# MoE expert loop: load thresholds for the short paths, filler for the skipped slot block, earlier one-hot tiles and w2 peaks

A Trainium2 kernel in raw Bass, reviewed for correctness before it was run.

## The reference

~~~python
import numpy as np
import jax
import jax.numpy as jnp
def _softmax(x, axis=-1):
    return jax.nn.softmax(x, axis=axis)
def _gelu(x):
    return jax.nn.gelu(x, approximate=True)
def _silu(x):
    return jax.nn.silu(x)
def _sigmoid(x):
    return jax.nn.sigmoid(x)
def _layernorm(x, axis=-1, eps=1e-05):
    m = jnp.mean(x, axis=axis, keepdims=True)
    v = jnp.var(x, axis=axis, keepdims=True)
    return (x - m) / jnp.sqrt(v + eps)
def _scatter_add(tgt, idx, src, axis=0):
    return tgt.at[idx].add(src)
def _segment_sum(src, seg, n):
    return jax.ops.segment_sum(src, seg, n)
kernel_name = 'mk_flamingo_gated_d1_seqx_r4_ab3ac4'
def setup_inputs(seed: int=0):
    np.random.seed(seed)
    _w = jnp.asarray
    def _rec_inputs():
        import jax
        import jax.numpy as jnp
        _rk = jax.random.key(seed)
        x = -7.109e-05 + 0.9999 * jax.random.normal(jax.random.fold_in(_rk, 1), (4, 512, 512), jnp.float32)
        _lenS = 512 - jax.random.randint(jax.random.fold_in(_rk, 7), (4,), 0, max(1, 512 // 4) + 1, jnp.int32)
        _lenS2 = 512 - jax.random.randint(jax.random.fold_in(_rk, 8), (4,), 0, max(1, 512 // 4) + 1, jnp.int32)
        _ctx_2048P = jax.random.normal(jax.random.fold_in(_rk, 11), (4, 16, 512), jnp.float32)
        _ctx_2048c = jax.random.dirichlet(jax.random.fold_in(_rk, 511), 0.3 * jnp.ones((16,), jnp.float32), (4, 512))
        _ctx_2048t = jnp.einsum('bsk,bkd->bsd', _ctx_2048c, _ctx_2048P)
        _ctx_2048t = _ctx_2048t * jax.lax.rsqrt(jnp.mean(jnp.square(_ctx_2048t)) + 1e-12) * 0.953939
        ctx_2048 = -3.05549e-07 + 0.0199987 * (_ctx_2048t + 0.3 * jax.random.normal(jax.random.fold_in(_rk, 611), (4, 512, 512), jnp.float32))
        _g = jax.random.normal(jax.random.fold_in(_rk, 9001), (2, 1), jnp.float32)
        _g = jnp.sign(_g) * jnp.maximum(jnp.abs(_g), 1.0) + (_g == 0) * 1.0
        g_xattn = _g[0]
        g_ffn = _g[1]
        return (x, ctx_2048, g_xattn, g_ffn)
    x, ctx_2048, g_xattn, g_ffn = _rec_inputs()
    def _L0_xattn_setup():
        import jax, jax.numpy as jnp
        import numpy as np
        FP8_MAX = 448.0
        ACT_EPS = 0.0001
        W_EPS = 1e-06
        BLK = 128
        def quant_dequant_act_1x128(x):
            E, M, K = x.shape
            xb = x.reshape(E, M, K // BLK, BLK)
            amax = jnp.max(jnp.abs(xb), axis=-1, keepdims=True)
            safe = jnp.maximum(amax, ACT_EPS)
            q = (xb * (FP8_MAX / safe)).astype(jnp.float8_e4m3fn)
            return (q.astype(jnp.float32) * (safe / FP8_MAX)).reshape(E, M, K)
        def quant_dequant_weight_128x128(w):
            E, N, K = w.shape
            wb = w.reshape(E, N // BLK, BLK, K // BLK, BLK)
            amax = jnp.max(jnp.abs(wb), axis=(2, 4), keepdims=True)
            safe = jnp.maximum(amax, W_EPS)
            q = (wb * (FP8_MAX / safe)).astype(jnp.float8_e4m3fn)
            return (q.astype(jnp.float32) * (safe / FP8_MAX)).reshape(E, N, K)
        key = jax.random.key(seed)
        kx, kw = jax.random.split(key)
        E, M, K, N = (8, 1024, 512, 512)
        x = jax.random.normal(kx, (E, M, K), dtype=jnp.float32)
        weight = jax.random.normal(kw, (E, N, K), dtype=jnp.float32) * 0.02
        return {'x': x, 'weight': weight}
    _L0_xattn_all = _L0_xattn_setup()
    _L0_xattn_in = {k: v for k, v in _L0_xattn_all.items() if k in ()}
    del _L0_xattn_all
    def _L0_ffn_setup():
        import jax, jax.numpy as jnp
        import numpy as np
        import math
        D_MODEL = 512
        D_FF = 2048
        NUM_EXPERTS = 8
        TOP_K = 2
        CAPACITY_FACTOR = 1.25
        BATCH, SEQ = (4, 512)
        def _moe_forward(x, Wg, w1, w2):
            B, T, d = x.shape
            S = B * T
            E, K = (NUM_EXPERTS, TOP_K)
            C = math.ceil(CAPACITY_FACTOR * S * K / E)
            xr = x.reshape(S, d)
            probs = jax.nn.softmax(xr @ Wg, axis=-1)
            gate_vals, expert_idx = jax.lax.top_k(probs, K)
            flat_e = expert_idx.reshape(-1)
            oh = jax.nn.one_hot(flat_e, E, dtype=jnp.int32)
            pos = jnp.sum((jnp.cumsum(oh, axis=0) - 1) * oh, axis=1)
            kept = pos < C
            i = jnp.arange(S * K)
            slot = i % K * S + i // K
            sentinel = S * K
            pos_w = jnp.where(kept, pos, C)
            dispatch_mask = jnp.full((E, C), sentinel, dtype=jnp.int32)
            dispatch_mask = dispatch_mask.at[flat_e, pos_w].set(slot.astype(jnp.int32), mode='drop')
            combine_weights = (gate_vals * kept.reshape(S, K)).T
            dispatched = xr[dispatch_mask.reshape(-1) % S].reshape(E, C, d)
            h = jax.nn.relu(jnp.einsum('ecd,edf->ecf', dispatched, w1))
            expert_out = jnp.einsum('ecf,efd->ecd', h, w2)
            rerouted = jnp.zeros((S * K + 1, d), dtype=expert_out.dtype)
            rerouted = rerouted.at[dispatch_mask.reshape(-1)].set(expert_out.reshape(-1, d))
            rerouted = rerouted[:-1].reshape(K, S, d)
            out = jnp.einsum('ks,ksm->sm', combine_weights, rerouted)
            return out.reshape(B, T, d)
        key = jax.random.key(seed)
        k1, k2, k3, k4 = jax.random.split(key, 4)
        x = jax.random.normal(k1, (BATCH, SEQ, D_MODEL), dtype=jnp.float32)
        Wg = jax.random.normal(k2, (D_MODEL, NUM_EXPERTS), dtype=jnp.float32) * 0.02
        w1 = jax.random.normal(k3, (NUM_EXPERTS, D_MODEL, D_FF), dtype=jnp.float32) * 0.02
        w2 = jax.random.normal(k4, (NUM_EXPERTS, D_FF, D_MODEL), dtype=jnp.float32) * 0.02
        return {'x': x, 'Wg': Wg, 'w1': w1, 'w2': w2}
    _L0_ffn_all = _L0_ffn_setup()
    _L0_ffn_in = {k: v for k, v in _L0_ffn_all.items() if k in ('Wg', 'w1', 'w2')}
    del _L0_ffn_all
    return {'x': x, 'ctx_2048': ctx_2048, 'g_xattn': g_xattn, 'g_ffn': g_ffn, 'L0_ffn_Wg': _L0_ffn_in['Wg'], 'L0_ffn_w1': _L0_ffn_in['w1'], 'L0_ffn_w2': _L0_ffn_in['w2']}
def reference(x, ctx_2048, g_xattn, g_ffn, L0_ffn_Wg, L0_ffn_w1, L0_ffn_w2):
    import jax
    import jax.numpy as jnp
    def _L0_xattn_ref(x, weight):
        import jax, jax.numpy as jnp
        import numpy as np
        FP8_MAX = 448.0
        ACT_EPS = 0.0001
        W_EPS = 1e-06
        BLK = 128
        def quant_dequant_act_1x128(x):
            E, M, K = x.shape
            xb = x.reshape(E, M, K // BLK, BLK)
            amax = jnp.max(jnp.abs(xb), axis=-1, keepdims=True)
            safe = jnp.maximum(amax, ACT_EPS)
            q = (xb * (FP8_MAX / safe)).astype(jnp.float8_e4m3fn)
            return (q.astype(jnp.float32) * (safe / FP8_MAX)).reshape(E, M, K)
        def quant_dequant_weight_128x128(w):
            E, N, K = w.shape
            wb = w.reshape(E, N // BLK, BLK, K // BLK, BLK)
            amax = jnp.max(jnp.abs(wb), axis=(2, 4), keepdims=True)
            safe = jnp.maximum(amax, W_EPS)
            q = (wb * (FP8_MAX / safe)).astype(jnp.float8_e4m3fn)
            return (q.astype(jnp.float32) * (safe / FP8_MAX)).reshape(E, N, K)
        xq = quant_dequant_act_1x128(x)
        wq = quant_dequant_weight_128x128(weight)
        return jnp.einsum('emk,enk->emn', xq, wq)
    def _L0_ffn_ref(x, Wg, w1, w2):
        import jax, jax.numpy as jnp
        import numpy as np
        import math
        D_MODEL = 512
        D_FF = 2048
        NUM_EXPERTS = 8
        TOP_K = 2
        CAPACITY_FACTOR = 1.25
        BATCH, SEQ = (4, 512)
        def _moe_forward(x, Wg, w1, w2):
            B, T, d = x.shape
            S = B * T
            E, K = (NUM_EXPERTS, TOP_K)
            C = math.ceil(CAPACITY_FACTOR * S * K / E)
            xr = x.reshape(S, d)
            probs = jax.nn.softmax(xr @ Wg, axis=-1)
            gate_vals, expert_idx = jax.lax.top_k(probs, K)
            flat_e = expert_idx.reshape(-1)
            oh = jax.nn.one_hot(flat_e, E, dtype=jnp.int32)
            pos = jnp.sum((jnp.cumsum(oh, axis=0) - 1) * oh, axis=1)
            kept = pos < C
            i = jnp.arange(S * K)
            slot = i % K * S + i // K
            sentinel = S * K
            pos_w = jnp.where(kept, pos, C)
            dispatch_mask = jnp.full((E, C), sentinel, dtype=jnp.int32)
            dispatch_mask = dispatch_mask.at[flat_e, pos_w].set(slot.astype(jnp.int32), mode='drop')
            combine_weights = (gate_vals * kept.reshape(S, K)).T
            dispatched = xr[dispatch_mask.reshape(-1) % S].reshape(E, C, d)
            h = jax.nn.relu(jnp.einsum('ecd,edf->ecf', dispatched, w1))
            expert_out = jnp.einsum('ecf,efd->ecd', h, w2)
            rerouted = jnp.zeros((S * K + 1, d), dtype=expert_out.dtype)
            rerouted = rerouted.at[dispatch_mask.reshape(-1)].set(expert_out.reshape(-1, d))
            rerouted = rerouted[:-1].reshape(K, S, d)
            out = jnp.einsum('ks,ksm->sm', combine_weights, rerouted)
            return out.reshape(B, T, d)
        return _moe_forward(x, Wg, w1, w2)
    x = x + jnp.tanh(g_xattn[0]) * _L0_xattn_ref(_layernorm(x, axis=-1), ctx_2048)
    x = x + jnp.tanh(g_ffn[0]) * _L0_ffn_ref(_layernorm(x, axis=-1), L0_ffn_Wg, L0_ffn_w1, L0_ffn_w2)
    return x
_drawn_inputs = setup_inputs
def setup_inputs(seed=0):
    import zlib
    import numpy as np
    out = dict(_drawn_inputs(seed))
    spreads = {}
    factors = {}
    for name, (base, spread) in spreads.items():
        noise = np.random.default_rng([zlib.crc32(name.encode()), seed]).standard_normal(out[name].shape)
        drawn = base * np.exp(spread * noise) if base else spread * noise
        out[name] = jnp.asarray(drawn.astype(out[name].dtype))
    for name, factor in factors.items():
        out[name] = (out[name] * factor).astype(out[name].dtype)
    return out
~~~

## The kernel before

This version passed the check below.

Parts that the change does not touch are left out, as marked.

~~~python
from contextlib import ExitStack
import concourse.bass as bass
from concourse import mybir
F32 = mybir.dt.float32
F16 = mybir.dt.float16
I32 = mybir.dt.int32
ALU = mybir.AluOpType
ACT = mybir.ActivationFunctionType
X = mybir.AxisListType.X
P = 128
B, T, D = 4, 512, 512
E, F = 8, 2048
S = B * T
C = 640
MT = T // P
NT = S // P
KD = D // P
NF = F // P
NS = C // P
WIDE = 512
FULL = WIDE // P
REST = C - WIDE
EPS = 1e-5
FP8_MAX = 448.0
ACT_EPS, W_EPS = 1e-4, 1e-6
EXPONENT = 0x7F800000
TOP_MANTISSA = 0x00400000
SNAP = 2.0 ** 20
SNAP_MIN = 1.5 * 2.0 ** 14
W_TOP = 32.0
W_LEAST = 2.0 ** -100
GATE_SCALE = 2.0 ** 14
SKIP = 4096.0
def need(eng, sem, value):
    if not isinstance(value, int) or value > 0:
        eng.wait_ge(sem, value)
def alone(eng, sem):
    eng.sem_inc(sem, 1)
class Chain:
    def __init__(self, eng, sem, base, steps):
        self.eng, self.sem, self.base, self.steps, self.n = eng, sem, base, steps, 0
    def step(self, ins):
        ins.then_inc(self.sem, 1)
        self.n += 1
        self.eng.wait_ge(self.sem, self.base + self.n)
    def end(self):
        assert self.n == self.steps, (self.n, self.steps)
def build(nc, x, ctx_in, g_xattn, g_ffn, wg, w1, w2, out, xsplit):
    with ExitStack() as stack:
        def sb(name, shape, dt):
            return stack.enter_context(nc.sbuf_tensor(name, shape, dt))
        def ps(name, shape, dt):
            return stack.enter_context(nc.psum_tensor(name, shape, dt))
        def sem(name):
            return stack.enter_context(nc.semaphore(name))
# ... lines 56 to 66 left out
        KB = 256
# ... lines 68 to 75 left out
        acc = cut(92, 10).rearrange("p (s d) -> p s d", s=NS)
        x_all = cut(0, 32).rearrange("p (i d) -> p i d", i=NT)
        xq = cut(32, 8)
        snap = cut(40, 8)
# ... lines 80 to 85 left out
        logits, prob, chosen, count_a, count_b, pos = (
            cut(96, 3)[:, j * NT * E:(j + 1) * NT * E].rearrange("p (i e) -> p i e", i=NT) for j in range(6))
        ident32 = cut(99, 1)[:, 0:P]
        ident16 = sb("ident16", [P, P], F16)
        before = sb("before", [P, P], F16)
        ones16 = sb("ones16", [P, P], F16)
        lower_e = sb("lower_e", [P, E, E], F32)
        slot_iota = sb("slot_iota", [P, C], F16)
# ... lines 94 to 117 left out
        c_up = sb("c_up", [P, MT * KD], F32)
        chosen16 = sb("chosen16", [P, NT, E], F16)
        loads = sb("loads", [P, E], I32)
        row_a = sb("row_a", [P, NT], F32)
        slots = sb("slots", [P, E, NT], F32)
        marks = sb("marks", [P, E, NT, 3], F16)
        slot_now = sb("slot_now", [P, NT], F32)
        marks_now = sb("marks_now", [P, NT, 3], F16)
        onehot = sb("onehot", [P, 2, C], F16)
        found = sb("found", [P, NS, 3], F32)
# ... lines 128 to 139 left out
        w_unscale = sb("w_unscale", [P, 2], F32)
        above = cut(32, 4).rearrange("p (i e f) -> p i e f", i=NT, e=E)
        equal = cut(36, 4).rearrange("p (i e f) -> p i e f", i=NT, e=E)
        mm1 = [ps(f"mm1_{i}", [P, 2, 512], F32) for i in range(2)]
        mm2 = [ps(f"mm2_{i}", [P, D], F32) for i in range(2)]
        marks_ps = ps("marks_ps", [P, 512], F32)
        xT_ps = ps("xT_ps", [P, 2 * KD, P], F16)
        def products(f):
            return mm1[f % 2][:, :, :].rearrange("p c h -> p (c h)")[:, 0:C]
        turn = [mm1[k // 2][:, k % 2, :] for k in range(KD)]
        prod = [mm2[0][:, :], mm2[1][:, :], xT_ps[:, :, :].rearrange("p j t -> p (j t)").bitcast(F32), marks_ps[:, :]]
        xT_banks = [xT_ps, mm2[0][:, :].bitcast(F16).rearrange("p (j t) -> p j t", j=2 * KD)]
        logit_ps = marks_ps[:, 0:MT * E].rearrange("p (m e) -> p m e", m=MT)
        within_ps = marks_ps[:, 0:NT * E].rearrange("p (i e) -> p i e", i=NT)
        total_ps = mm1[0][:, 0, 0:NT * E].rearrange("p (i e) -> p i e", i=NT)
        found_ps = marks_ps[:, 0:NS * 3].rearrange("p (s c) -> p s c", s=NS)
        names = """x_first x_rest ctx_landed consts_in w1_in0 w1_in1 w1_in2 w1_in3 w2_in0 w2_in1
# ... lines 157 to 161 left out
        peak1_in peak1_out peak2_in peak2_out scale1_ready scale2_ready scaling
        peaked now_ready w1_hi w1_lo w2_hi w2_lo mm1_done hidden_hi hidden_done mm2_done combined
        turned_slots xT_ready""".split()
        q = {n: sem(n) for n in names}
# ... lines 166 to 171 left out
        FIND_STEPS, SCALE_STEPS = 3, 3
        WF = NF // KD
        block = stack.enter_context(nc.Block())
        @block.sync
        def _(sp):
            sp.dma_start(x_all[:, 0:MT, :], x_t[:, 0:MT, :]).then_inc(q["x_first"], 16)
            sp.dma_start(cq.rearrange("p (m d) -> p m d", m=MT), ctx_t[0]).then_inc(q["ctx_landed"], 16)
            sp.dma_start(x_all[:, MT:NT, :], x_t[:, MT:NT, :]).then_inc(q["x_rest"], 16)
            def load_w1(e, after):
                for k in range(KD):
                    if after is not None:
                        sp.wait_ge(q["w1_lo"], after + k + 1)
                    sp.dma_start(w1_stage[:, k, :], w1_t[e, :, k, :]).then_inc(w1_in[k], 16)
            def load_w2(e, after):
                for k in range(KD):
                    if after is not None:
                        sp.wait_ge(q["w2_lo"], after + WF * (k + 1))
                    sp.dma_start(w2_stage[:, WF * k:WF * (k + 1), :],
# ... lines 190 to 193 left out
            def store(b):
# ... lines 195 to 197 left out
                sp.wait_ge(q["split_out"], 16 * b + 16)
                sp.sem_inc(q["split_free"], 1)
            load_w1(0, None)
            load_w2(0, None)
            sp.sem_inc(q["split_free"], 1)
            load_context(1)
            with nc.sync.Fori(1, B - 1) as b:
                load_context(b + 1)
                store(b - 1)
            store(B - 2)
            store(B - 1)
            with nc.sync.Fori(0, E - 1) as e:
                load_w1(e + 1, e * KD)
                load_w2(e + 1, e * NF)
        @block.gpsimd
        def _(pool):
            pool.dma_start(wg_sb[:, :, :], wg_t).then_inc(q["consts_in"], 16)
            pool.dma_start(gains[:, 0:1], g_xattn.unsqueeze(0).broadcast_to([P, 1])).then_inc(q["consts_in"], 16)
            pool.dma_start(gains[:, 1:2], g_ffn.unsqueeze(0).broadcast_to([P, 1])).then_inc(q["consts_in"], 16)
            for t, v in ((ident32, 0.0), (ident16, 0.0), (before, 0.0), (ones16, 1.0), (lower_e, 0.0)):
                last = nc.gpsimd.memset(t[:], v)
            last.then_inc(q["const_base"], 1)
            pool.wait_ge(q["const_base"], 1)
            for t in (ident32, ident16):
                nc.gpsimd.affine_select(out=t[:, :], in_=t[:, :], compare_op=ALU.not_equal, fill=1.0, base=0,
                                        pattern=[[-1, P]], channel_multiplier=1)
            nc.gpsimd.affine_select(out=before[:, :], in_=before[:, :], compare_op=ALU.is_ge, fill=1.0, base=0,
                                    pattern=[[-1, P]], channel_multiplier=1)
            nc.gpsimd.affine_select(out=lower_e[:, :, :], in_=lower_e[:, :, :], compare_op=ALU.is_ge, fill=1.0,
                                    base=0, pattern=[[-1, E], [1, E]], channel_multiplier=0)
            nc.gpsimd.iota(slot_iota[:, :], [[1, C]], base=0, channel_multiplier=0,
                           allow_small_or_imprecise_dtypes=True)
            nc.gpsimd.iota(marks[:, :, :, 0], [[0, E], [P, NT]], base=1, channel_multiplier=1,
                           allow_small_or_imprecise_dtypes=True).then_inc(q["consts"], 1)
            def context_peaks(b):
                pool.wait_ge(q["ctop"], b + 1)
                alone(pool, q["pool_passed"])
                nc.gpsimd.partition_all_reduce(c_all[:, :], c_top[:, :], P,
                                               bass.bass_isa.ReduceOp.max).then_inc(q["ctop_all"], 1)
            def low_rows(b):
                pool.wait_ge(q["xn_hi"], b + 1)
                alone(pool, q["pool_passed"])
                nc.gpsimd.tensor_tensor(xn_split[:, :, 1, :], xn[:, :, :], xn_split[:, :, 0, :],
                                        ALU.subtract).then_inc(q["split_ready"], 1)
            context_peaks(0)
            context_peaks(1)
            with nc.gpsimd.Fori(1, B - 1) as b:
                context_peaks(b + 1)
                low_rows(b - 1)
            def weight_peak(j, n):
                pool.wait_ge(q[f"peak{j + 1}_in"], n + 1)
                alone(pool, q["pool_passed"])
                nc.gpsimd.partition_all_reduce(peak_all[:, j:j + 1], peak[:, j:j + 1], P,
                                               bass.bass_isa.ReduceOp.max).then_inc(q[f"peak{j + 1}_out"], 1)
            def gather_x(n):
                pool.wait_ge(q["idx_ready"], n + 1)
                alone(pool, q["pool_passed"])
                for s in range(NS):
                    pool.indirect_dma_start(
                        x_slots[:, s, :], None, xsplit,
                        bass.IndirectOffsetOnAxis(ap=row_next[:, s:s + 1], axis=0)).then_inc(x_got[s], 16)
            def gather_acc():
                for s in range(NS):
                    pool.indirect_dma_start(
                        acc[:, s, :], None, out_rows,
                        bass.IndirectOffsetOnAxis(ap=row_next[:, s:s + 1], axis=0)).then_inc(acc_got[s], 16)
            def scatter(e, s):
                pool.wait_ge(q["combined"], e * NS + s + 2)
                alone(pool, q["pool_passed"])
                pool.indirect_dma_start(
                    out_rows, bass.IndirectOffsetOnAxis(ap=back_now[:, s:s + 1], axis=0), acc[:, s, :], None,
                    bounds_check=S - 1, oob_is_err=False).then_inc(rows_back[s], 16)
            low_rows(B - 2)
            weight_peak(0, 0)
            low_rows(B - 1)
            pool.wait_ge(q["rows_out"], 16 * B)
            pool.wait_ge(q["split_out"], 16 * B)
            gather_x(0)
            gather_acc()
            weight_peak(1, 0)
            with nc.gpsimd.Fori(0, E - 1) as e:
                weight_peak(0, e + 1)
                gather_x(e + 1)
                for s in range(NS - 1):
                    scatter(e, s)
                weight_peak(1, e + 1)
                scatter(e, NS - 1)
                for s in range(NS):
                    pool.wait_ge(rows_back[s], 16 * e + 16)
                    alone(pool, q["pool_passed"])
                gather_acc()
            for s in range(NS):
                scatter(E - 1, s)
            for s in range(NS):
                pool.wait_ge(rows_back[s], 16 * E)
        @block.tensor
        def _(pe):
            def turn_inputs(b):
                pe.wait_ge(q["cq_ready"], b + 1)
                for k in range(KD):
                    for m in range(MT):
                        mm = pe.transpose(turn[k][:, m * P:(m + 1) * P], cq[:, (m * KD + k) * P:(m * KD + k + 1) * P],
                                          ident32[:, :])
                    mm.then_inc(q["cT_turned"], 1)
                pe.wait_ge(q["xq_ready"], b + 1)
                for k in range(KD):
                    pe.wait_ge(q["cqT_ready"], b * KD + k + 1)
                    for m in range(MT):
                        mm = pe.transpose(turn[k][:, m * P:(m + 1) * P], xq[:, (m * KD + k) * P:(m * KD + k + 1) * P],
                                          ident32[:, :])
                    mm.then_inc(q["xT_turned"], 1)
                pe.wait_ge(q["xqT_ready"], b * KD + KD)
            def attend(b, logits):
                for m in range(MT):
                    need(pe, q["prod_read"], (b - 1) * MT + m + 1)
                    if m == MT - 1:
                        need(pe, q["logits_read"], logits)
                    for k in range(KD):
                        mm = pe.matmul(prod[m], xqT[:, k, m * P:(m + 1) * P], cqT[:, k, :],
                                       start=(k == 0), stop=(k == KD - 1))
                    mm.then_inc(q["prod_done"], 1)
            def router(b, logits=None):
                pe.wait_ge(q["xn_ready"], b + 1)
                for k in range(KD):
                    for m in range(MT):
                        mm = pe.transpose(turn[k][:, m * P:(m + 1) * P], xn[:, m, k * P:(k + 1) * P], ident32[:, :])
                    mm.then_inc(q["xnT_turned"], 1)
                pe.wait_ge(q["xnT_ready"], b * KD + KD)
                if logits is not None:
                    pe.wait_ge(q["logits_read"], logits)
                for m in range(MT):
                    for k in range(KD):
                        mm = pe.matmul(logit_ps[:, m, :], xnT[:, k, m * P:(m + 1) * P], wg_sb[:, k, :],
                                       start=(k == 0), stop=(k == KD - 1))
                mm.then_inc(q["logits_done"], 1)
            pe.wait_ge(q["consts"], 1)
            turn_inputs(0)
            attend(0, 0)
            pe.wait_ge(q["consts_in"], 48)
            with nc.tensor.Fori(1, B - 1) as b:
                turn_inputs(b)
                router(b - 1)
                attend(b, b)
            turn_inputs(B - 1)
            attend(B - 1, B - 2)
            pe.wait_ge(q["prod_read"], B * MT)
            router(B - 2)
            router(B - 1, B - 1)
            pe.wait_ge(q["chosen_ready"], 1)
            flat = chosen16[:, :, :].rearrange("p i e -> p (i e)")
            pe.matmul(marks_ps[:, 0:NT * E], before[:, :], flat, start=True, stop=True)
            pe.matmul(mm1[0][:, 0, 0:NT * E], ones16[:, :], flat, start=True, stop=True).then_inc(q["counts_done"], 1)
            def find(n, i):
                if i == 0:
                    pe.wait_ge(q["found_read"], n + 1)
                pe.wait_ge(q["onehot_ready"], n * NT + i + 1)
                for s in range(NS):
                    mm = pe.matmul(found_ps[:, s, :], onehot[:, i % 2, s * P:(s + 1) * P], marks_now[:, i, :],
                                   start=(i == 0 and s == 0), stop=(i == NT - 1), skip_group_check=True)
                mm.then_inc(q["found_done"], 1)
            def turn_slots(n, s, into=xT_ps, free=None):
                pe.wait_ge(x_got[s], 16 * n + 16)
                need(pe, q["xT_ready"], n * NS + s if free is None else free)
                for j in range(2 * KD):
                    mm = pe.transpose(into[:, j, :], x_slots[:, s, j * P:(j + 1) * P], ident16[:, :])
                mm.then_inc(q["turned_slots"], 1)
            for i in range(NT):
                find(0, i)
            for s in range(NS):
                turn_slots(0, s, xT_banks[s % 2], s - 1)
            def expert(e, last, rest):
                pe.wait_ge(q["w1_lo"], e * KD + KD)
                pe.wait_ge(q["xT_ready"], e * NS + NS)
                blocks = [(0, WIDE)] + ([(WIDE, rest)] if rest else [])
                for f in range(NF):
                    pe.wait_ge(q["hidden_done"], e * NF + f + 1)
                    cols = slice(f * P, (f + 1) * P)
                    for k in range(KD):
                        for wh, xh in ((0, 0), (0, 1), (1, 0)):
                            for start, size in blocks:
                                mm = pe.matmul(products(f)[:, start:start + size], w1_split[:, wh, k, cols],
                                               xT[:, xh * KD + k, start:start + size],
                                               start=(k == 0 and wh + xh == 0), stop=(k == KD - 1 and wh == 1))
                    mm.then_inc(q["mm1_done"], 1)
                    if not last:
                        find(e + 1, f)
                for s in range(NS if rest else FULL):
                    if s != 1:
                        pe.wait_ge(q["combined"], e * NS + max(s, 1))
                    for f in range(NF):
                        if not last and f % (NF // 2) == 0 and 3 <= 2 * s + f // (NF // 2) < 3 + NS:
                            turn_slots(e + 1, 2 * s + f // (NF // 2) - 3)
                        if s == 0:
                            pe.wait_ge(q["w2_lo"], e * NF + f + 1)
                            pe.wait_ge(q["hidden_done"], e * NF + f + 3)
                        for hh, wh in ((0, 0), (0, 1), (1, 0)):
                            mm = pe.matmul(mm2[s % 2][:, :], hidden[:, hh, f, s * P:(s + 1) * P], w2_split[:, wh, f, :],
                                           start=(f == 0 and hh + wh == 0), stop=(f == NF - 1 and hh == 1))
                    mm.then_inc(q["mm2_done"], 1)
                if not rest:
                    pe.wait_ge(q["mm2_done"], e * NS + FULL)
                    pe.sem_inc(q["mm2_done"], 1)
            def expert_by_load(e, last):
                load = pe.value_load(loads[0:1, bass.ds(e, 1)], min_val=0, max_val=S)
                with pe.If(load <= WIDE - 20):
                    expert(e, last, 0)
                with pe.Else():
                    with pe.If(load <= WIDE + 8):
                        expert(e, last, REST // 2)
                    with pe.Else():
                        expert(e, last, REST)
            pe.wait_ge(q["loads_ready"], 1)
            with nc.tensor.Fori(0, E - 1) as e:
                expert_by_load(e, False)
            expert_by_load(E - 1, True)
        @block.scalar
        def _(act):
            def x_tile(b, m):
                return x_all[:, bass.ds(b * MT + m, 1), :].rearrange("p o d -> p (o d)")
            def split_w1(n, k):
                act.wait_ge(q["scale1_ready"], n + 1)
                nc.scalar.activation(w1_split[:, 0, k, :], w1_stage[:, k, :], ACT.Copy,
                                     scale=w_scale[:, 0:1]).then_inc(q["w1_hi"], 1)
            def copy_turned(b, turned, done, dst):
                for k in range(KD):
                    act.wait_ge(turned, b * KD + k + 1)
                    nc.scalar.activation(dst[:, k, :], turn[k], ACT.Copy).then_inc(done, 1)
            def centre(b):
                act.wait_ge(q["var1"], b + 1)
                nc.scalar.activation(std[:, :], var_eps[:, :], ACT.Sqrt).then_inc(q["std1_ready"], 1)
                for m in range(MT):
                    last = nc.scalar.activation(xq[:, m * D:(m + 1) * D], x_tile(b, m), ACT.Identity,
                                                bias=neg_mean[:, m:m + 1])
                last.then_inc(q["centred"], 1)
            def normalise(b):
                act.wait_ge(q["var2"], b + 1)
                nc.scalar.activation(std_b[:, :], var_eps2[:, :], ACT.Sqrt).then_inc(q["std2_ready"], 1)
                act.wait_ge(q["norm_scale"], b + 1)
                act.wait_ge(q["split_free"], b + 1)
                for m in range(MT):
                    last = nc.scalar.activation(xn[:, m, :], x_tile(b, m), ACT.Identity, bias=shift[:, m:m + 1],
                                                scale=rstd_b[:, m:m + 1])
                last.then_inc(q["xn_ready"], 1)
                act.wait_ge(q["xn_ready"], b + 1)
                nc.scalar.activation(xn_split[:, :, 0, :], xn[:, :, :], ACT.Copy).then_inc(q["xn_hi"], 1)
            def keep_logits(b):
                act.wait_ge(q["logits_done"], b + 1)
                nc.scalar.activation(logits[:, bass.ds(b * MT, MT), :], logit_ps, ACT.Copy).then_inc(q["logits_read"], 1)
            def up(b):
                act.wait_ge(q["x_up_ready"], b + 1)
                for j in range(MT * KD):
                    last = nc.scalar.activation(xq[:, j * P:(j + 1) * P], xq[:, j * P:(j + 1) * P], ACT.Copy,
                                                scale=x_up[:, j // KD, j % KD:j % KD + 1])
                last.then_inc(q["x_upped"], 1)
            def context_up(b):
                act.wait_ge(q["c_up_ready"], b + 1)
                for j in range(MT * KD):
                    last = nc.scalar.activation(cq[:, j * P:(j + 1) * P], cq[:, j * P:(j + 1) * P], ACT.Copy,
                                                scale=c_up[:, j:j + 1])
                last.then_inc(q["c_upped"], 1)
            def down(b):
                act.wait_ge(q["x_rounded"], b + 1)
                for j in range(MT * KD):
                    last = nc.scalar.activation(xq[:, j * P:(j + 1) * P], xq[:, j * P:(j + 1) * P], ACT.Copy,
                                                scale=x_deq[:, j // KD, j % KD:j % KD + 1])
# ... lines 463 to 471 left out
            context_up(1)
            with nc.scalar.Fori(1, B - 1) as b:
                up(b)
                down(b)
# ... lines 476 to 498 left out
            def expert(e, last):
                for f in range(NF):
# ... lines 501 to 504 left out
                    nc.scalar.activation(w2_split[:, 0, f, :], w2_stage[:, f, :], ACT.Copy,
                                         scale=w_scale[:, 1:2]).then_inc(q["w2_hi"], 1)
                if not last:
                    for s in range(NS):
                        if s < KD:
                            split_w1(e + 1, s)
                        copy_slots(e + 1, s)
            with nc.scalar.Fori(0, E - 1) as e:
                expert(e, False)
            expert(E - 1, True)
        @block.vector
        def _(dve):
            V = nc.vector
            dve.sem_inc(q["hidden_done"], 2)
            dve.sem_inc(q["combined"], 1)
            dve.sem_inc(q["found_read"], 1)
            def x_tile(b, m):
                return x_all[:, bass.ds(b * MT + m, 1), :].rearrange("p o d -> p (o d)")
# ... lines 523 to 542 left out
            def statistics(b, landed):
# ... lines 544 to 554 left out
                dve.wait_ge(q["ctx_landed"], 16 * b + 16)
                V.tensor_reduce(c_top[:, :], blocks(cq), X, ALU.max, apply_absolute_value=True).then_inc(q["ctop"], 1)
                ch.end()
            def quantise(b):
# ... lines 559 to 568 left out
                ch.step(V.tensor_reduce(top.rearrange("p m k -> p (m k)"), blocks(xq), X, ALU.max,
                                        apply_absolute_value=True))
                ch.step(V.tensor_tensor(top, top, over(rstd[:, :], KD), ALU.mult))
                ch.step(V.tensor_scalar(x_safe[:, :, :], top, ACT_EPS, None, ALU.max))
# ... lines 573 to 608 left out
            def w_peak(n, j):
                parts = (top1, top2)[j]
                V.tensor_reduce(peak[:, j:j + 1], parts[:, :], X, ALU.max).then_inc(q[f"peak{j + 1}_in"], 1)
            def w_scales(n, j, steps):
                ch = Chain(dve, q["scaling"], steps, SCALE_STEPS)
                dve.wait_ge(q[f"peak{j + 1}_out"], n + 1)
                u = unit[:, j:j + 1]
# ... lines 616 to 622 left out
            def peak_w1(n, i):
                if i % (NF // KD) == 0:
                    dve.wait_ge(w1_in[i // (NF // KD)], 16 * n + 16)
                part = w1_stage[:, i // (NF // KD), :].rearrange("p (j f) -> p j f", j=NF // KD)[:, i % (NF // KD), :]
                return V.tensor_reduce(top1[:, i:i + 1], part, X, ALU.max, apply_absolute_value=True)
            def peak_w2(n, k):
                dve.wait_ge(w2_in[k], 16 * n + 16)
                return V.tensor_reduce(top2[:, k:k + 1], w2_stage[:, WF * k:WF * (k + 1), :].rearrange(
                    "p f d -> p (f d)"), X, ALU.max, apply_absolute_value=True)
            def low_w1(n, k):
                dve.wait_ge(q["w1_hi"], n * KD + k + 1)
# ... lines 634 to 639 left out
            dve.wait_ge(q["tanh_ready"], 1)
            with nc.vector.Fori(1, B - 1) as b:
                quantise(b)
                scale_context(b)
# ... lines 644 to 653 left out
            residual(B - 1)
            w_scales(0, 0, 0)
            for k in range(KD):
                low_w1(0, k)
# ... lines 658 to 661 left out
            mine = over(logits[:, :, :], E)
            other = logits[:, :, :].unsqueeze(2).broadcast_to([P, NT, E, E])
            ch.step(V.tensor_tensor(above, other, mine, ALU.is_gt))
            ch.step(V.tensor_tensor(equal, other, mine, ALU.is_equal))
            ch.step(V.tensor_tensor(equal, equal, lower_e[:, :, :].unsqueeze(1).broadcast_to([P, NT, E, E]), ALU.mult))
            ch.step(V.tensor_tensor(above, above, equal, ALU.add))
            ch.step(V.tensor_reduce(chosen[:, :, :], above, X, ALU.add))
# ... lines 669 to 675 left out
            ch.step(V.tensor_copy(count_a[:, :, :], total_ps))
            src, dst = count_a, count_b
            step = 1
            while step < NT:
                V.tensor_copy(dst[:, 0:step, :], src[:, 0:step, :])
                ch.step(V.tensor_tensor(dst[:, step:NT, :], src[:, step:NT, :], src[:, 0:NT - step, :], ALU.add))
                src, dst, step = dst, src, 2 * step
            V.tensor_copy(loads[:, :], src[:, NT - 1, :]).then_inc(q["loads_ready"], 1)
            ch.step(V.tensor_tensor(dst[:, :, :], src[:, :, :], total_ps, ALU.subtract))
            ch.step(V.tensor_tensor(pos[:, :, :], dst[:, :, :], within_ps, ALU.add))
            ch.step(V.tensor_scalar(count_a[:, :, :], pos[:, :, :], float(C), None, ALU.is_lt))
            ch.step(V.tensor_tensor(chosen[:, :, :], chosen[:, :, :], count_a[:, :, :], ALU.mult))
            ch.step(V.scalar_tensor_tensor(pos[:, :, :], pos[:, :, :], 1.0, chosen[:, :, :], ALU.add, ALU.mult))
            V.tensor_scalar(slots[:, :, :].rearrange("p e i -> p i e"), pos[:, :, :], -1.0, None, ALU.add)
            ch.step(V.scalar_tensor_tensor(prob[:, :, :], prob[:, :, :], GATE_SCALE, chosen[:, :, :],
                                           ALU.mult, ALU.mult))
            dve.wait_ge(q["consts"], 1)
            high = marks[:, :, :, 1].rearrange("p e i -> p i e")
            ch.step(V.tensor_copy(high, prob[:, :, :]))
            ch.step(V.tensor_tensor(marks[:, :, :, 2].rearrange("p e i -> p i e"), prob[:, :, :], high, ALU.subtract))
            def pick(n, steps):
                V.tensor_copy(slot_now[:, :], slots[:, bass.ds(n, 1), :].rearrange("p o i -> p (o i)"))
                V.tensor_copy(marks_now[:, :, :].rearrange("p i c -> p (i c)"),
                              marks[:, bass.ds(n, 1), :, :].rearrange("p o i c -> p (o i c)")).then_inc(q["picked"], 1)
                dve.wait_ge(q["picked"], steps)
            def onehot_tile(n, i, free):
                if free is not None:
                    dve.wait_ge(q["found_done"], free)
                V.tensor_scalar(onehot[:, i % 2, :], slot_iota[:, :], slot_now[:, i:i + 1], None,
                                ALU.is_equal).then_inc(q["onehot_ready"], 1)
            def read_list(n):
                ch = Chain(dve, q["ln1"], B * LN1_STEPS + n * FIND_STEPS, FIND_STEPS)
                dve.wait_ge(q["found_done"], n * NT + NT)
                V.tensor_copy(found[:, :, :], found_ps).then_inc(q["found_read"], 1)
                dve.wait_ge(q["found_read"], n + 2)
                V.tensor_scalar(empty[:, :], found[:, :, 0], 0.0, SKIP, ALU.is_equal, ALU.mult)
                ch.step(V.tensor_scalar(row_next[:, :], found[:, :, 0], -1.0, 0.0, ALU.add, ALU.max))
                ch.step(V.tensor_tensor(gate_next[:, :], found[:, :, 1], found[:, :, 2], ALU.add))
                V.scalar_tensor_tensor(back_next[:, :], found[:, :, 0], -1.0, empty[:, :], ALU.add, ALU.add)
                ch.step(V.tensor_scalar(gate_next[:, :], gate_next[:, :], tanhs[:, 1:2], None, ALU.mult))
                V.tensor_scalar(gate_next[:, :], gate_next[:, :], 1.0 / GATE_SCALE, None,
                                ALU.mult).then_inc(q["idx_ready"], 1)
                ch.end()
            pick(0, 2)
            for i in range(NT):
                onehot_tile(0, i, i - 1 if i >= 2 else None)
            read_list(0)
            for k in range(KD):
                last = peak_w2(0, k)
            last.then_inc(q["picked"], 1)
            dve.wait_ge(q["picked"], 3)
            w_peak(0, 1)
            w_scales(0, 1, SCALE_STEPS)
            def expert(e, last):
                n = e + 1
                if not last:
                    pick(n, e + 4)
                for f in range(NF):
                    if not last:
                        onehot_tile(n, f, n * NT + f - 1)
                    dve.wait_ge(q["hidden_hi"], e * NF + f + 1)
                    V.scalar_tensor_tensor(hidden[:, 1, f, :], products(f), 0.0, hidden[:, 0, f, :],
                                           ALU.max, ALU.subtract).then_inc(q["hidden_done"], 1)
                    dve.wait_ge(q["w2_hi"], e * NF + f + 1)
                    V.scalar_tensor_tensor(w2_split[:, 1, f, :], w2_stage[:, f, :], w_scale[:, 1:2],
                                           w2_split[:, 0, f, :], ALU.mult, ALU.subtract).then_inc(q["w2_lo"], 1)
                    if not last:
                        ins = peak_w1(n, f)
                        if f == NF - 1:
                            ins.then_inc(q["peaked"], 1)
                            dve.wait_ge(q["peaked"], e * 2 + 1)
                            w_peak(n, 0)
                for s in range(NS):
                    dve.wait_ge(acc_got[s], 16 * e + 16)
                V.tensor_scalar(gate_now[:, :], gate_next[:, :], w_unscale[:, 0:1], w_unscale[:, 1:2],
                                ALU.mult, ALU.mult)
                V.tensor_copy(back_now[:, :], back_next[:, :]).then_inc(q["now_ready"], 1)
                dve.wait_ge(q["now_ready"], e + 1)
                if not last:
                    read_list(n)
                    w_scales(n, 0, (e + 1) * 2 * SCALE_STEPS)
                for s in range(NS):
                    if not last:
                        if s < KD:
                            low_w1(n, s)
                        if s > 0:
                            ins = peak_w2(n, s - 1)
                        if s == NS - 1:
                            ins.then_inc(q["peaked"], 1)
                            dve.wait_ge(q["peaked"], e * 2 + 2)
                            w_peak(n, 1)
                    dve.wait_ge(q["mm2_done"], e * NS + s + 1)
                    V.scalar_tensor_tensor(acc[:, s, :], mm2[s % 2][:, :], gate_now[:, s:s + 1], acc[:, s, :],
                                           ALU.mult, ALU.add).then_inc(q["combined"], 1)
                if not last:
                    w_scales(n, 1, (e + 1) * 2 * SCALE_STEPS + SCALE_STEPS)
            with nc.vector.Fori(0, E - 1) as e:
                expert(e, False)
            expert(E - 1, True)
_INS = ["x", "ctx_2048", "g_xattn", "g_ffn", "L0_ffn_Wg", "L0_ffn_w1", "L0_ffn_w2"]
def kernel(**inputs):
    import numpy as np
    import concourse.bacc as bacc
    from concourse.bass_utils import run_bass_kernel_spmd as run
    nc = bacc.Bacc("TRN2", target_bir_lowering=False, num_devices=1)
    arrays, args = {}, []
    for name in _INS:
        a = np.ascontiguousarray(inputs[name])
        arrays["in_" + name] = a
        args.append(nc.dram_tensor("in_" + name, a.shape, mybir.dt.from_np(a.dtype), kind="ExternalInput").ap())
    args.append(nc.dram_tensor("out_0", (B, T, D), F32, kind="ExternalOutput").ap())
    args.append(nc.dram_tensor("x_split", (S, 2 * D), F16, kind="Internal").ap())
    build(nc, *args)
    return run(nc, [arrays], core_ids=[0]).results[0]["out_0"]
~~~

## The change

The change tightens the schedule of the eight-expert loop. The tensor engine now picks its 512-, 576- or 640-column path at the exact load limits, and on the short path a tiny identity matmul stands in for the fifth slot block and signals `mm2_done`. The vector engine builds each one-hot tile one step ahead of the `find` that uses it. It also finishes the next expert's w2 peak one block earlier, so that the w2 scale is computed before the last combine; the Pool queue moves its all-reduce to match.

~~~diff
--- before.py
+++ after.py
@@ -277,12 +277,13 @@
             weight_peak(1, 0)
             with nc.gpsimd.Fori(0, E - 1) as e:
                 weight_peak(0, e + 1)
                 gather_x(e + 1)
-                for s in range(NS - 1):
+                for s in range(KD - 1):
                     scatter(e, s)
                 weight_peak(1, e + 1)
-                scatter(e, NS - 1)
+                for s in range(KD - 1, NS):
+                    scatter(e, s)
                 for s in range(NS):
                     pool.wait_ge(rows_back[s], 16 * e + 16)
                     alone(pool, q["pool_passed"])
                 gather_acc()
@@ -394,16 +395,17 @@
                             mm = pe.matmul(mm2[s % 2][:, :], hidden[:, hh, f, s * P:(s + 1) * P], w2_split[:, wh, f, :],
                                            start=(f == 0 and hh + wh == 0), stop=(f == NF - 1 and hh == 1))
                     mm.then_inc(q["mm2_done"], 1)
                 if not rest:
-                    pe.wait_ge(q["mm2_done"], e * NS + FULL)
-                    pe.sem_inc(q["mm2_done"], 1)
+                    pe.wait_ge(q["combined"], e * NS + FULL)
+                    pe.matmul(mm2[FULL % 2][:, 0:E], ident16[:, :], ones16[:, 0:E], start=True,
+                              stop=True).then_inc(q["mm2_done"], 1)
             def expert_by_load(e, last):
                 load = pe.value_load(loads[0:1, bass.ds(e, 1)], min_val=0, max_val=S)
-                with pe.If(load <= WIDE - 20):
+                with pe.If(load <= WIDE):
                     expert(e, last, 0)
                 with pe.Else():
-                    with pe.If(load <= WIDE + 8):
+                    with pe.If(load <= WIDE + REST // 2):
                         expert(e, last, REST // 2)
                     with pe.Else():
                         expert(e, last, REST)
             pe.wait_ge(q["loads_ready"], 1)
@@ -729,11 +731,12 @@
             def expert(e, last):
                 n = e + 1
                 if not last:
                     pick(n, e + 4)
+                    onehot_tile(n, 0, n * NT - 1)
                 for f in range(NF):
-                    if not last:
-                        onehot_tile(n, f, n * NT + f - 1)
+                    if not last and f + 1 < NT:
+                        onehot_tile(n, f + 1, n * NT + f)
                     dve.wait_ge(q["hidden_hi"], e * NF + f + 1)
                     V.scalar_tensor_tensor(hidden[:, 1, f, :], products(f), 0.0, hidden[:, 0, f, :],
                                            ALU.max, ALU.subtract).then_inc(q["hidden_done"], 1)
                     dve.wait_ge(q["w2_hi"], e * NF + f + 1)
@@ -757,19 +760,18 @@
                 for s in range(NS):
                     if not last:
                         if s < KD:
                             low_w1(n, s)
-                        if s > 0:
-                            ins = peak_w2(n, s - 1)
-                        if s == NS - 1:
+                            ins = peak_w2(n, s)
+                        if s == KD - 1:
                             ins.then_inc(q["peaked"], 1)
                             dve.wait_ge(q["peaked"], e * 2 + 2)
                             w_peak(n, 1)
+                        if s == KD:
+                            w_scales(n, 1, (e + 1) * 2 * SCALE_STEPS + SCALE_STEPS)
                     dve.wait_ge(q["mm2_done"], e * NS + s + 1)
                     V.scalar_tensor_tensor(acc[:, s, :], mm2[s % 2][:, :], gate_now[:, s:s + 1], acc[:, s, :],
                                            ALU.mult, ALU.add).then_inc(q["combined"], 1)
-                if not last:
-                    w_scales(n, 1, (e + 1) * 2 * SCALE_STEPS + SCALE_STEPS)
             with nc.vector.Fori(0, E - 1) as e:
                 expert(e, False)
             expert(E - 1, True)
 _INS = ["x", "ctx_2048", "g_xattn", "g_ffn", "L0_ffn_Wg", "L0_ffn_w1", "L0_ffn_w2"]
~~~

## The check

The check is the build for the chip, then a run in the instruction-level simulator with its race detector on. The run must end, and the outputs must be finite and agree with the reference within bounds. The ways it can end:

A. it passes
B. a data race: two accesses to the same memory (SBUF, PSUM or DRAM) that nothing orders, a PSUM bank conflict among them
C. a semaphore race: a wait that different increments can meet, or an increment or clear that is not ordered with a wait and can change what the wait sees
D. deadlock or hang: instructions wait on each other for ever, whether the build finds the cycle, the simulator stops, or the run times out
E. NaN or inf turns up in an output or on the way
F. wrong values: finite, but they differ from the reference by more than the check allows
G. a read of memory that was never written or still holds another tile's data, or an access out of bounds
H. the build refuses the kernel: no space, an operand or instruction that the hardware rules do not allow, or a check of the builder such as low-precision accumulation
I. the chip stops the program with an error

## The review, before the run

**Filler matmul, `mm2[FULL % 2][:, 0:E]`.** This is a new PSUM write, so it deserves the least trust.
- FULL is 4, so the bank is `mm2[0]`, last written by block 2 and read by combine 2. `combined` starts at 1 and combine (e, s) brings it to `e*NS + s + 2`. The wait for `e*NS + 4` is therefore met exactly by combine 2.
- Combine 3 reads `mm2[1]`, another bank, so there is no bank conflict.
- The next writer of `mm2[0]` is block 0 of expert e+1. It waits for `(e+1)*NS + 1`, which is combine (e, 4).
- `mm2_done` gains four increments from the blocks and one from the filler, five per expert on every branch. Matmuls complete in order, so the fourth increment cannot be the filler's.
- Combine 4 reads all 512 columns, of which the filler writes eight. `start=True` clears bits, not data (the Trainium skill, "PSUM — Partial Sum Buffer"), so the others keep block 2's finite values. `router` relies on the same thing when four groups share the `logit_ps` bank before one read.
- Empty slots have `found` = 0, so `gate_now` is 0 and `back_now` is 4095. That is above `bounds_check=S - 1`, and those rows are never stored.
- Both operands are fp16 and were ready at `consts`; the output is fp32.

**Thresholds.** `loads` is the full count per expert, and ranks run from 0.
- A load of at most 512 fills slots 0..511; at most 576 fills 0..575. Both limits are exact.
- With `rest` = 64, columns 576..639 of `products(f)` are stale. Their banks are `turn[1]` and `turn[3]`, written in full by the last xn transposes and later by other experts, so they are initialised and finite. The gate is 0 on those rows.
- `turn_slots` needs 2s + half from 3 to 7, which s = 0..3 covers, so the short path still turns all five blocks.

**One-hot tiles.** Tile i reuses the buffer of tile i-2, so it needs `found_done >= n*NT + i - 1`.
- Tile 0 waits for `n*NT - 1`, which is find (n-1, 14). Tile f+1 waits for `n*NT + f`, which is find (n, f-1). Both are right.
- There are 1 + 15 = 16 tiles per trip, which matches `onehot_ready`.
- Deadlock: at step f the vector engine waits for find (n, f-1). That needs tile f-1, made at step f-2, and mm1 f-1, which needs hidden f-3. Both lie behind the vector engine, so there is no cycle.
- `pick` overwrites `marks_now` only after `read_list(n-1)` has waited for all sixteen finds.

**w2 peak and scale.**
- `peak_w2(n, s)` waits for `w2_in[s]`. The sync queue loads it once `w2_lo` is complete, which happens in the f loop, so no combine is needed first.
- `peaked` still reaches `e*2 + 2`, now at s = 3, and `w_peak` follows that wait.
- Pool runs scatters 0..2, the last needing `combined >= e*NS + 4` (combine 2), then `weight_peak(1, e+1)`. The vector engine asks for `peak2_out` only at s = 4. No cycle.
- The `scaling` bases keep their order: `w_scales(n, 0)`, then `w_scales(n, 1)`.
- Rewriting `w_scale[:, 1:2]` at s = 4 is safe: every ScalarE read for expert e ended before the last `w2_hi` wait. `gate_now` was computed from `w_unscale` before the block loop.
- An earlier scale must not let ScalarE overwrite `w2_split` while mm2 of expert e reads it. The start of that ScalarE loop is not shown. Its hidden step needs mm1 of e+1, which the tensor engine issues after all mm2 of e, so the scale signal should not be the guard.

**Checked and safe in a line each.**
- `back_now` changes only after `acc_got`, which follows all `rows_back` waits.
- `peak[:, 1:2]` is rewritten only after the previous `peak2_out` wait.
- `low_w1(n, s)` needs `split_w1(n, s)`, behind `copy_slots(n, s-1)`; its transposes come early enough in blocks 1 and 2.
- The tensor engine's wait on `combined` precedes nothing that combine 2 needs.

Chances: A 90%, B 3%, C 1%, D 2%, E 1%, F 1%, G 1%, H 1%, I 0%.

Forecast: A

## The result

The version passed the check.

## Which parts matter

Each of these was run through the same check:

- the change without its part at lines 281 to 284 (from `for s in range(NS - 1):`) of the kernel before: passed the check
- the change without its part at lines 398 to 405 (from `pe.wait_ge(q["mm2_done"], e * NS + FULL)`) of the kernel before: passed the check
- the change without its part at lines 733 to 735 (from `for f in range(NF):`) of the kernel before: passed the check

## Why

The version passed with the race detector on. It also passed in three runs that each left one part of the change out. No one of those three parts therefore repairs a fault in the rest that the check can see. The counts below say why each of those places holds; the earlier w2 scale rests partly on lines left out.

**The filler matmul.** `combined` starts at 1, and combine (e, s) brings it to `e*NS + s + 2`. The line `pe.wait_ge(q["combined"], e * NS + FULL)` asks for `e*NS + 4`, which is combine 2, the last reader of `mm2[0]` before the filler.
- Block 3 waited only for `e*NS + 3`, combine 1. A filler without its own wait, or with a value one lower, could have written `mm2[0]` while combine 2 read it.
- Block 0 of the next expert waits for `(e+1)*NS + 1`, combine (e, 4), so the bank is not rewritten too early.
- Four blocks and the filler give `mm2_done` five increments, `NS`, as the vector engine's `e * NS + s + 1` needs. One short would have left combine 4 waiting.
- Combine 4 reads finite leftovers under a gate of 0. An empty slot has `back_next` = 0 - 1 + 4096 = 4095, above `bounds_check=S - 1`, so it is not stored.

The run without this part restored both the plain `sem_inc` and the old thresholds. It passed; whether any load there was at most 492, so that the plain `sem_inc` ran, is not shown.

**The thresholds.** Ranks run from 0, so a load of 512 fills columns 0..511 and a load of 576 fills 0..575. Computing 64 extra columns against a larger limit could have left real tokens, whose gates are not 0, on stale columns. By the reference, 2048 tokens pick two experts each, so eight loads sum to 4096 and at least one is at most 512. If `loads` counts those picks, the short path ran. Whether any load fell in 493..512 or 521..576, where the new limits choose differently, is not shown.

**One-hot tiles.** Tile f+1 reuses the buffer of tile f-1, read by find (n, f-1). That find brings `found_done` to `n*NT + f`, exactly the value in `onehot_tile(n, f + 1, n * NT + f)`. A value one lower would allow the buffer to be overwritten during the read. One tile before the loop and fifteen in it make sixteen. The run with the old order passed too.

**The Pool order.** In the vector engine's code, combine 3 stands before `w_scales(n, 1, ...)` at s = 4, which waits for `peak2_out`. In the old Pool code, `scatter(e, 3)` stands before `weight_peak(1, e + 1)` and needs `e*NS + 5`, combine 3. That combine is already past, so neither order makes a cycle, and the run with the old Pool loop passed. Had `w_scales` stood ahead of combine 3, the old Pool order would have deadlocked: the vector engine would wait for the peak, and the Pool queue for combine 3.

**The earlier w2 scale.** Before the change, the scale was ready only after combine 4, hence after every mm2 of expert e. Now it comes before combine 4, while block 4 may still read `w2_split`. Had ScalarE's write to `w2_split[:, 0, f, :]` been held back by the scale alone, this would be a race. Any other guard would stand in lines left out; the detector reported nothing. The vector engine's own write to `w2_split[:, 1, f, :]` follows `hidden_hi` of e+1. This part was in the version's own run and in all three runs above; no run of the change without it is shown.

## On a chip

A simulator pass shows no speed on the chip: the Trainium skill's "SBUF — State Buffer" says a VectorE operation with two SBUF inputs and a Pool operation that reads SBUF can block each other, so the moved peaks and scales may or may not save time. That the filler clears accumulation bits but leaves block 2's data in the other columns in place rests on "PSUM — Partial Sum Buffer". No chip run is shown.

## The review in hindsight

The forecast of a pass was right. The deciding step was the count on the filler: "The wait for `e*NS + 4` is therefore met exactly by combine 2", together with five increments of `mm2_done` on every branch. The one-hot count, "Tile f+1 waits for `n*NT + f`, which is find (n, f-1)", closed the second place where one unit would have made a race. The runs with these parts left out passed too, so the check shows no part of the rest that depends on either.

The review called the filler the place of least trust. The counts close its ordering from printed lines. The weaker link was the guard on ScalarE's next write to `w2_split`, since the change removed an ordering that the late scale used to give. The review saw this and wrote "so the scale signal should not be the guard", an inference over lines left out. The tensor engine's order is printed; for the ScalarE side only the pass supports it, and no blame falls there.

## What to carry to other kernels

When a signal is moved earlier, list every ordering its old place gave for free, and find the line that gives each one now. When a skipped block gets a stand-in that writes a real buffer, give it its own wait on that buffer's last reader, because, with two buffers used in turn, the wait of the block before it covers a different buffer. For a two-deep buffer filled one step ahead, count which read frees the slot and compare that number with the wait. When a blocking wait moves on one engine, check in code order what the engine it waits for must finish first.
